# A change to a kernel

A Trainium2 kernel in raw Bass. Each change is traced through the code before it is run; then its result is given, and at the end why.

## The inputs

From the reference program:

~~~python
kernel_name = 'mk_flamingo_gated_d4_seqx_r8_2e169e'
~~~

The reference program's inputs, by name, type and shape:

~~~text
x: float32 [16, 56, 256]
ctx_2048: float32 [16, 1500, 256]
mask_BxSxS2_ff0: float32 [16, 56, 1500]
mask_1xSxS2_ff0: float32 [1, 56, 1500]
g_xattn: float32 [4]
g_ffn: float32 [4]
L0_ffn_w_gate_up: float32 [1408, 256]
L0_ffn_w_down: float32 [256, 704]
L1_xattn_Wq: float32 [256, 256]
L1_xattn_Wg: float32 [256, 256]
L1_xattn_bg: float32 [256]
L1_xattn_Wkv: float32 [512, 256]
L1_xattn_Wo: float32 [256, 256]
L1_ffn_ln1_w: float32 [256]
L1_ffn_ln2_w: float32 [256]
L1_ffn_Wq: float32 [256, 4096]
L1_ffn_Wk: float32 [256, 512]
L1_ffn_Wv: float32 [256, 512]
L1_ffn_Wo: float32 [4096, 256]
L1_ffn_Wr: float32 [256, 32]
L1_ffn_expert_bias: float32 [32]
L1_ffn_Wg: float32 [32, 256, 128]
L1_ffn_Wu: float32 [32, 256, 128]
L1_ffn_Wd: float32 [32, 128, 256]
L1_ffn_Wsg: float32 [256, 128]
L1_ffn_Wsu: float32 [256, 128]
L1_ffn_Wsd: float32 [128, 256]
L2_xattn_wq: float32 [256, 256]
L2_xattn_bq: float32 [256]
L2_xattn_wk: float32 [256, 256]
L2_xattn_bk: float32 [256]
L2_xattn_wv: float32 [256, 256]
L2_xattn_bv: float32 [256]
L2_xattn_wo: float32 [256, 256]
L2_xattn_bo: float32 [256]
L2_ffn_W_fc: float32 [1024, 256]
L2_ffn_W_proj: float32 [256, 1024]
L3_xattn_Wq: float32 [256, 2048]
L3_xattn_bq: float32 [2048]
L3_xattn_Wk: float32 [256, 512]
L3_xattn_bk: float32 [512]
L3_xattn_Wv: float32 [256, 512]
L3_xattn_bv: float32 [512]
L3_xattn_Wo: float32 [2048, 256]
L3_xattn_qn_w: float32 [128]
L3_xattn_kn_w: float32 [128]
L3_ffn_expert_bias: float32 [8]
L3_ffn_gate_w: float32 [8, 256]
L3_ffn_w1: float32 [8, 128, 256]
L3_ffn_w2: float32 [8, 256, 128]
L3_ffn_w3: float32 [8, 128, 256]
L3_ffn_sw1: float32 [128, 256]
L3_ffn_sw2: float32 [256, 128]
L3_ffn_sw3: float32 [128, 256]
~~~

## The kernel

This version passes the check below. Parts that the changes do not touch are left out, as marked.

~~~python
from contextlib import ExitStack
import numpy as np
import concourse.bass as bass
from concourse import mybir
F32 = mybir.dt.float32
BF16 = mybir.dt.bfloat16
F32R = mybir.dt.float32r
ALU = mybir.AluOpType
ACT = mybir.ActivationFunctionType
AX = mybir.AxisListType
B, SQ, D, SK = 16, 56, 256, 1500
PAIRS = B // 2
SLOT = 64
TOKENS = B * SQ
# ... lines 15 to 17 left out
THIRD = SK // 3
HEADS = 16
ROUND = 12582912.0
# ... lines 21 to 35 left out
    inv = 1.0 / np.float32(10000.0) ** (np.arange(0, 128, 2, dtype=np.float32) / np.float32(128))
# ... lines 37 to 41 left out
class Tally:
    def __init__(self):
        self.n = 0
    def __call__(self):
        self.n += 1
        return self.n
class Stage:
    def __init__(self, nc, ctx, name, sems, kept="", side=None):
        self.nc, self.ctx, self.name, self.side = nc, ctx, name, side
# ... lines 51 to 55 left out
    def sb(self, name, shape, dt=F32):
        return self.ctx.enter_context(self.nc.sbuf_tensor(f"{self.name}_{name}", shape, dt, side=self.side))
    def ps(self, name, shape, dt=F32):
        return self.ctx.enter_context(self.nc.psum_tensor(f"{self.name}_{name}", shape, dt))
# ... lines 60 to 62 left out
        for n, after in zip(nums, nums[1:] + [None]):
# ... lines 64 to 69 left out
    def __init__(self, nc, ctx, name, weights, side=None):
        self.ctx = ctx
        self.st = Stage(nc, ctx, name, "weights_in", side=side)
# ... lines 73 to 95 left out
def every_row(source):
    return source.unsqueeze(0).to_broadcast([128, source.shape[0]])
# ... lines 98 to 115 left out
def spread(col, shape):
    return col.unsqueeze(2).to_broadcast([col.shape[0], col.shape[1], shape])
# ... lines 118 to 123 left out
    def __init__(self, st, i=""):
# ... lines 125 to 135 left out
    v.tensor_scalar(ln.var[:, :], ln.mv[:, 1:2], 1e-5, None, ALU.add).then_inc(s["var_ready"], 1)
# ... lines 137 to 140 left out
def layernorm_vector(v, s, step, ln, x_tile, n=0):
# ... lines 142 to 145 left out
    g.tensor_tensor(ln.rstd[:, :], ln.var[:, :], minus_half[:, 0:1], ALU.pow).then_inc(s["rstd_ready"], 1)
def transpose_pair(pe, out_bank, src, ident):
    pe.transpose(out_bank[:, 0:128], src[:, 0:128], ident)
    return pe.transpose(out_bank[:, 128:256], src[:, 128:256], ident)
def quantise_vector(v, s, step, src, scratch, q, scale, inv):
    v.tensor_reduce(scale, src, AX.X, ALU.max, apply_absolute_value=True).then_inc(s["v"], 1)
    v.wait_ge(s["v"], step())
    v.tensor_scalar(scale, scale, 1.0 / 127.0, 1e-8, ALU.mult, ALU.max).then_inc(s["v"], 1)
    v.wait_ge(s["v"], step())
    v.reciprocal(inv, scale).then_inc(s["v"], 1)
    v.wait_ge(s["v"], step())
    v.tensor_scalar(scratch, src, inv, ROUND, ALU.mult, ALU.add).then_inc(s["v"], 1)
    v.wait_ge(s["v"], step())
    v.tensor_scalar(scratch, scratch, ROUND, 127.0, ALU.subtract, ALU.min).then_inc(s["v"], 1)
    v.wait_ge(s["v"], step())
    v.tensor_scalar(q, scratch, -127.0, None, ALU.max).then_inc(s["q_ready"], 1)
class Banks:
    def __init__(self, st, name, count):
        self.tiles = [st.ps(f"{name}{j}", [128, 512]) for j in range(count)]
        self.filled_sems = [st.sem[f"filled_{name}{j}"] for j in range(count)]
        self.copied_sems = [st.sem[f"copied_{name}{j}"] for j in range(count)]
        self.order = {}
# ... lines 168 to 232 left out
def head_attention(nc, core, kind, w, gate):
    RING = 32
    with ExitStack() as ctx:
        st = Stage(nc, ctx, f"xh{kind}",
                   "stored v here high_done low_done q_high q_low keys_high "
                   "var_ready rstd_ready xn_ready q_ready q_rows neg_max exp_done weighed oT_ready divided added "
                   "ctx_in parts_out values_in0 values_in1 mask_in0 mask_in1 "
                   + bank_sems("s", 4) + " " + bank_sems("t", 3) + " " + bank_sems("o", 1))
        s = st.sem
        sb, tb, ob = Banks(st, "s", 4), Banks(st, "t", 3), Banks(st, "o", 1)
# ... lines 243 to 245 left out
        ctxT = st.sb("ctxT", [128, 2, SK])
# ... lines 247 to 257 left out
        row = st.sb("row", [128, D])
        mask = [st.sb(f"mask{i}", [128, SK if kind == 2 else 2 * THIRD]) for i in range(2 if kind == 2 else 1)]
        if kind == 2:
            keys_high, keys_low = (st.sb(n, [128, 2, SK], F32R) for n in ("keys_high", "keys_low"))
            wkvT_high, wkvT_low = (st.sb(n, [128, 2, 2, D], F32R) for n in ("wkvT_high", "wkvT_low"))
            wqT, woT = st.sb("wqT", [128, 2, D], BF16), st.sb("woT", [128, 2, D], BF16)
# ... lines 264 to 270 stand in the diff
        plan = heads_plan(kind)
        for op, at in plan:
# ... lines 273 to 288 left out
            if op in ("Y", "Y2", "Y3"):
# ... lines 290 to 302 stand in the diff
                    n = 0
                    def load(dst, src):
                        nonlocal n
                        n += 1
                        sy.dma_start(dst, src).then_inc(b["load"], 16)
# ... lines 308 to 334 stand in the diff
                        v.tensor_copy(mask[0][:, 2 * THIRD - SQ:2 * THIRD], c[:, C_ADD0:C_ADD0 + SQ]).then_inc(b["padded"], 1)
# ... lines 336 to 370 stand in the diff
            @block.sync
            def _(sy):
                def context_here(b):
                    if b < B:
                        sy.wait_ge(s["ctx_in"], 16 * (b + 1))
                        sy.sem_inc(s["here"], 1)
# ... lines 377 to 403 left out
            def _(pe):
# ... lines 405 to 424 left out
                def make_values(b, low, high):
                    for i in range(low, high):
                        bank, filled = sb.take(pe, ("v", b, i))
                        for j in range(2):
                            n = 2 * i + j
                            at = slice(n * KC, (n + 1) * KC)
                            parts = [pair for k in range(2) for pair in split_parts(
# ... lines 432 to 519 left out
            def _(v):
# ... lines 521 to 584 left out
                for op, m in plan:
# ... lines 586 to 597 left out
                    elif op == "K":
                        b, h = m
                        for j in range(3):
# ... lines 601 to 603 left out
                            v.scalar_tensor_tensor(out=keys_low[:, h, cols], in0=bank[:, 0:THIRD], scalar=bk_col[:, h:h + 1],
                                                   in1=whole(keys_high[:, h, cols]), op0=ALU.add,
                                                   op1=ALU.subtract).then_inc(copied, 1)
                    elif op == "QB":
                        v.wait_ge(s["q_high"], 2 * m + 2)
                        source = ln.xnT[:, :, :].rearrange("p k (b q) -> p (k b) q", b=2)
                        for h in range(2):
                            high, low = (x[m % 2][:, :, :, h, :].rearrange("p k b q -> p (k b) q") for x in (queries_high, queries_low))
                            v.scalar_tensor_tensor(out=low, in0=source, scalar=c[:, C_PAIR + h:C_PAIR + h + 1], in1=whole(high),
# ... lines 613 to 619 stand in the diff
                            bank, copied = sb.get(v, ("v", m[0], i))
# ... lines 621 to 626 left out
                    elif op == "X":
# ... lines 628 to 648 left out
            def _(a):
                def copy_pair(key, dst, bf=False):
                    bank, copied = sb.get(a, key)
                    src = bank[:, 0:128].bitcast(BF16) if bf else bank[:, 0:D]
# ... lines 653 to 728 left out
        st = Stage(nc, ctx, "xq", "v made var_ready rstd_ready xn_ready w_high w_low squared summed norm_ready scaled "
                                  "q_high q_low stored0 stored1 ctx_in padded mask_in " + bank_sems("s", 4) + " " + bank_sems("t", 4), side="right")
        s = st.sem
        sb, tb = Banks(st, "s", 4), Banks(st, "t", 4)
# ... lines 733 to 740 left out
        wq, bq_all = early.tensors["wq"], early.tensors["bq_all"]
# ... lines 742 to 881 left out
                        a.activation(parts[name][0][:, :, :], early.tensors[name][:, :, :], ACT.Copy).then_inc(s["w_high"], 1)
# ... lines 883 to 913 left out
        to, last = (b + i // 4, 1 - i // 4), (b, i // 4)
# ... lines 915 to 928 left out
        parts = {name: [weights.sb(f"{name}_{part}", [128, 2, 512], F32R) for part in ("high", "low")] for name in ("wk", "wv")}
        ctx_high, ctx_low = (weights.sb(n, [128, 2, SK], F32R) for n in ("ctx_high", "ctx_low"))
        mask = weights.sb("mask", [128, SK])
# ... lines 932 to 934 left out
        st = Stage(nc, ctx, "xg",
                   "made q_in0 q_in1 parts_in0 parts_in1 parts_in2 squared summed norm_ready scaled keys_high "
                   "neg_max exp_done recip p_ready weighed "
                   + bank_sems("s", 4) + " " + bank_sems("t", 3) + " " + bank_sems("o", 1))
        s = st.sem
        sb, tb, ob = Banks(st, "s", 4), Banks(st, "t", 3), Banks(st, "o", 1)
# ... lines 941 to 953 left out
        wo, bk_all = kept.tensors["wo"], kept.tensors["bk_all"]
        bv_col, kn_w = core.column("x3_bv"), core.column("x3_kn")
        plan = grouped_plan()
        for op, at in plan:
# ... lines 958 to 1225 left out
    v.tensor_reduce(scale, src, AX.X, ALU.max, apply_absolute_value=True).then_inc(s["v"], 1)
# ... lines 1227 to 1237 left out
def ffn_int8(nc, core, w, gate):
    INNER, TILES = 704, 8
    WIDE, HALF = 2 * INNER, INNER // 2
    UPS, DOWNS = chunks_of(WIDE), chunks_of(INNER)
    NU, ND = len(UPS), len(DOWNS)
    with ExitStack() as ctx:
        st = Stage(nc, ctx, "f0", "load scaled stored v up_ints down_ints q_ready var_ready rstd_ready xn_ready "
                                  "silu_done hidden most_copied added " + bank_sems("s", 4) + " " + bank_sems("t", 2) + " " + bank_sems("y", 1),
                   kept="up_scales down_scales")
        s = st.sem
        sb, tb, yb = Banks(st, "s", 4), Banks(st, "t", 2), Banks(st, "y", 1)
# ... lines 1249 to 1252 left out
        w_scale, w_inv = st.sb("w_scale", [128, NU + 2]), st.sb("w_inv", [128, NU + 2])
        up_all, down_all = st.sb("up_all", [128, WIDE]), st.sb("down_all", [128, D])
        scale, inv = st.sb("scale", [128, 2 * TILES]), st.sb("inv", [128, 2 * TILES])
        work = st.sb("work", [128, INNER])
        hidden, y = st.sb("hidden", [128, INNER]), st.sb("y", [128, D])
# ... lines 1258 to 1264 left out
            def _(sy):
                sy.dma_start(ups[:, :, :], w["gate_up"].rearrange("(k p) n -> p k n", p=128)).then_inc(s["load"], 16)
                sy.dma_start(downs[:, :, :], w["down"].rearrange("(k p) n -> p k n", p=128)).then_inc(s["load"], 16)
                for i, (first, last, columns, dst, arrived) in enumerate(((0, NU, WIDE, up_all, "up_scales"), (NU, NU + 2, D, down_all, "down_scales"))):
                    cols = slice(128 * first, 128 * first + columns)
                    sy.wait_ge(s["scaled"], i + 1)
                    sy.dma_start(w["scales"][cols].rearrange("(k p) -> p k", p=128), w_scale[:, first:last],
                                 allow_slow_non_contiguous=True).then_inc(s["stored"], 16)
                    sy.wait_ge(s["stored"], 16 * (i + 1))
                    sy.dma_start(dst[:, :], w["scales"][cols].unsqueeze(0).to_broadcast([128, columns])).then_inc(s[arrived], 16)
            @block.vector
            def _(v):
                step = Tally()
                v.wait_ge(s["load"], 32)
                quantise_many(v, s, step, ups[:, :, :], ups_int[:, :, :], w_scale[:, 0:NU], w_inv[:, 0:NU], s["up_ints"])
                quantise_many(v, s, step, downs[:, :, :], downs_int[:, :, :], w_scale[:, NU:NU + 2], w_inv[:, NU:NU + 2],
                              s["down_ints"])
# ... lines 1282 to 1385 left out
                            v.tensor_tensor(hidden[:, :], silu[u % 2][:, :], b_part[u % 2][:, :], ALU.mult).then_inc(s["hidden"], 1)
# ... lines 1387 to 1425 left out
                def _(g):
                    for op, u in plan:
                        if op == "norm":
                            ln = lns[u % 2]
                            layernorm_pool(g, s, ln, core.minus_half, u)
                            g.wait_ge(s["rstd_ready"], u + 1)
# ... lines 1432 to 1439 left out
        u, at = m // tile, m % tile
# ... lines 1441 to 1448 left out
def linear_attention(nc, core, w, gate, ahead):
    HV = D + 1
    PAIR = NKC // 2
    with ExitStack() as ctx:
        st = Stage(nc, ctx, "x1", "load keys_load ones weights_high low_weights high_done low_done var_ready rstd_ready xn_ready exp_q exp_g "
                                  "q_feature g_ready v exp_k cut_k kv_done taken kv_cut gated ctx_in0 ctx_in1 rows_in0 rows_in1 "
                   + bank_sems("s", 3) + " " + bank_sems("o", 4) + " " + bank_sems("t", 1))
        s = st.sem
        sb, ob, tb = Banks(st, "s", 3), Banks(st, "o", 4), Banks(st, "t", 1)
# ... lines 1458 to 1460 left out
        ctxT = [st.sb(f"ctxT{b}", [128, 2, SK]) for b in range(2)]
        ctx_rows = [st.sb(f"ctx_rows{b}", [KC, NKC, HV]) for b in range(2)]
        wqT, wgT, woT = (st.sb(n, [128, 2, D]) for n in ("wqT", "wgT", "woT"))
        wkvT = st.sb("wkvT", [128, 2, 2 * D])
# ... lines 1465 to 1490 left out
        with nc.Block() as block:
# ... lines 1492 to 1597 left out
            def _(v):
# ... lines 1599 to 1635 left out
                def divide(b):
# ... lines 1637 to 1640 left out
                    view = bank[r, 0:272].rearrange("p (h n) -> p h n", h=2)
# ... lines 1642 to 1734 left out
            def _(g):
                for op, m in plan:
                    if op == "L":
                        layernorm_pool(g, s, ln, core.minus_half, m)
                    elif op == "P":
                        g.wait_ge(s["exp_k"], m + 1)
                        g.tensor_scalar(k_exp[m % 4][:, :], k_exp[m % 4][:, :], 1.0, None, ALU.min).then_inc(s["cut_k"], 1)
        st.reset()
# ... lines 1743 to 1760 stand in the diff
        relu, hidden = ([st.sb(f"{n}{i}", [128, HID]) for i in range(2)] for n in ("relu", "hidden"))
        hid_high, hid_low = ([st.sb(f"{n}{i}", [128, HID // 128, 128], F32R) for i in range(2)] for n in ("hid_high", "hid_low"))
        ms, rstd, gated = (st.sb(n, [128, TILES]) for n in ("ms", "h_rstd", "gated"))
# ... lines 1764 to 1814 stand in the diff
                        mm = pe.transpose(view[:, i * 128:(i + 1) * 128], proj[:, k * HID + i * 128:k * HID + (i + 1) * 128],
                                          core.ident_bf[:, :])
                    mm.then_inc(tb.filled_sems[k], 1)
            @block.scalar
            def _(a):
                for i in range(8):
                    j, n = i % 4, i // 4
                    a.wait_ge(sb.filled_sems[j], n + 1)
                    a.activation(fcT[:, :, i * 128:(i + 1) * 128],
                                 sb.tiles[j][:, 0:128].bitcast(BF16).rearrange("p (k n) -> p k n", k=2),
                                 ACT.Copy).then_inc(sb.copied_sems[j], 1)
                for k in range(2):
                    a.wait_ge(tb.filled_sems[k], 1)
                    a.activation(projT[:, :, k * 128:(k + 1) * 128],
                                 tb.tiles[k][:, :].bitcast(BF16).rearrange("p (i n) -> p i n", i=8),
                                 ACT.Copy).then_inc(tb.copied_sems[k], 1)
# ... lines 1831 to 1948 left out
                def _(g):
                    for op, u in plan:
                        if op == "norm":
                            layernorm_pool(g, s, lns[u % 2], core.minus_half, u)
                            g.wait_ge(s["rstd_ready"], u + 1)
                        elif op == "turn":
                            g.wait_ge(s["ms_ready"], u + 1)
                            g.tensor_tensor(rstd[:, u:u + 1], ms[:, u:u + 1], core.minus_half[:, 0:1], ALU.pow).then_inc(s["h_rstd"], 1)
                            g.wait_ge(s["h_rstd"], u + 1)
# ... lines 1958 to 1960 left out
        self.experts, self.k, self.bias, self.normalise = experts, k, bias, normalise
# ... lines 1962 to 1998 left out
def store_weights(sy, s, t, router, dram, before=0):
# ... lines 2000 to 2011 left out
        ahead = [("V", u + 1, 0)] + [("R", u + 1, i) for i in range(9)] if u + 1 < tiles else []
        behind = [("A", u - 1, i) for i in range(4)] if u else []
        late = {n: [(op, u - 1, 0)] for n, op in ((0, "H2"), (1, "H3"), (2, "H1"), (4, "H4"), (7, "H5"))} if u else {}
        early = dict(zip(range(5), [[op] for op in norm(u + 2)] + [[("PT", u + 2, 0)]])) if u + 2 < tiles else {}
# ... lines 2016 to 2021 left out
        ahead = ahead[some:]
# ... lines 2023 to 2030 left out
def transformer_front(nc, core, w, residual, tokT, ahead):
    NH, KV, HD, TILES = 32, 4, 128, 8
    GROUPS = 1 + NH // 4
    with ExitStack() as ctx:
        st = Stage(nc, ctx, "f1a", "made v normed var_ready rstd_ready xn_ready squared ms_ready h_rstd h_ready half_done "
                                   "cos_done swapped turned rope masked exp_done p_ready routed x2_ready tok_ready stored "
                   + bank_sems("s", 4) + " " + bank_sems("t", 3) + " " + bank_sems("a", 1))
        s = st.sem
        sb, tb, ab = Banks(st, "s", 4), Banks(st, "t", 3), Banks(st, "a", 1)
# ... lines 2040 to 2044 left out
        wq, wo, wk, wv, wr, bias_all = (ahead.tensors[k] for k in ("wq", "wo", "wk", "wv", "wr", "bias_all"))
# ... lines 2046 to 2065 left out
            def _(sy):
                ahead.begin(sy)
                ahead.wait(sy)
            @block.vector
            def _(v):
                for tile in probs:
                    v.memset(tile[:, :, :, :], 0.0).then_inc(s["made"], 1)
                v.memset(outT[:, :, :, :], 0.0).then_inc(s["made"], 1)
# ... lines 2074 to 2100 left out
                def _(sy):
                    for u in range(TILES):
                        tb.copied(sy, ("wT", u))
                        store_weights(sy, s, t * TILES + u, router, w["f1_weights"], u)
# ... lines 2105 to 2355 left out
def router_front(nc, core, w, tokT):
    TILES = 8
    with ExitStack() as ctx:
# ... lines 2359 to 2367 left out
            def _(sy):
                sy.dma_start(wr[:, :, :], w["f3_gateT"].rearrange("(k p) n -> p k n", p=128)).then_inc(s["load"], 16)
                sy.dma_start(bias_all[:, :], w["L3_ffn_expert_bias"].unsqueeze(0).to_broadcast([128, 8])).then_inc(s["load"], 16)
                sy.wait_ge(s["load"], 32)
# ... lines 2372 to 2376 left out
        with nc.Fori(0, PAIRS // TILES) as t:
            with nc.Block() as block:
                @block.sync
                def _(sy):
                    for u in range(TILES):
                        tb.copied(sy, ("route", u))
                        store_weights(sy, s, t * TILES + u, router, w["f3_weights"], u)
# ... lines 2384 to 2421 left out
                def _(a):
                    for op, u in plan:
# ... lines 2424 to 2435 left out
                        elif op == "route":
                            if u:
                                a.wait_ge(s["stored"], 16 * u)
                            a.activation(router.weightsT[:, :], bank[0:8, 0:128], ACT.Copy).then_inc(copied, 1)
                @block.gpsimd
                def _(g):
                    for op, u in plan:
                        if op == "norm":
# ... lines 2444 to 2454 stand in the diff
        sums = [[st.ps(f"sum{o}{h}", [128, 512]) for h in range(2)] for o in range(2)]
# ... lines 2456 to 2459 left out
        wgu_high, wgu_low = ([st.sb(f"{n}{i}", [128, 2, 2 * 128], F32R) for i in range(3)] for n in ("wgu_high", "wgu_low"))
        wd_high, wd_low = ([st.sb(f"{n}{i}", [128, D], F32R) for i in range(3)] for n in ("wd_high", "wd_low"))
        tok_high, tok_low = (st.sb(n, [128, 2, TOKENS], F32R) for n in ("tok_high", "tok_low"))
        a_part = [st.sb(f"a_part{i}", [128, HALF]) for i in range(2)]
        b_part = [st.sb(f"b_part{i}", [128, HALF]) for i in range(2)]
# ... lines 2465 to 2470 stand in the diff
            sb.number(("a", n), ("b", n))
        sb.number(*[("y", i) for i in range(PAIRS)])
        def arrived(eng, x):
# ... lines 2474 to 2483 stand in the diff
                        sy.wait_ge(s["wgu_low"], x - RING + 1)
                        sy.wait_ge(s["wd_low"], x - RING + 1)
                        sb.copied(sy, ("b", 2 * (x - RING) + 1))
                    sy.dma_start(wgu[i][:, :, :], wgu_dram[e].rearrange("(k p) n -> p k n", p=128)).then_inc(arrives, 16)
# ... lines 2488 to 2493 stand in the diff
                    x, h = jobs[n]
                    pe.wait_ge(s["wgu_low"], x + 1)
                    half = slice(h * HALF, (h + 1) * HALF)
                    for m, key in enumerate((("a", n), ("b", n))):
                        bank, filled = sb.take(pe, key)
                        cols = slice(m * 128, (m + 1) * 128)
                        pairs = [pair for k in range(2) for pair in split_parts(
                            wgu_high[x % 3][:, k, cols], wgu_low[x % 3][:, k, cols], tok_high[:, k, half], tok_low[:, k, half])]
# ... lines 2502 to 2538 left out
            def _(v):
                def wgu_parts(x):
                    v.wait_ge(s["wgu_high"], x + 1)
                    v.tensor_tensor(wgu_low[x % 3][:, :, :], wgu[x % RING][:, :, :], whole(wgu_high[x % 3][:, :, :]),
                                    ALU.subtract).then_inc(s["wgu_low"], 1)
                def wd_parts(x):
                    v.wait_ge(s["wd_high"], x + 1)
                    v.tensor_tensor(wd_low[x % 3][:, :], wd[x % RING][:, :], whole(wd_high[x % 3][:, :]), ALU.subtract).then_inc(s["wd_low"], 1)
# ... lines 2547 to 2552 stand in the diff
                    v.tensor_tensor(tok_low[:, k, :], token_columns(k), whole(tok_high[:, k, :]), ALU.subtract).then_inc(s["tok_low"], 1)
                wd_parts(0)
                v.memset(yT[:, :, :, :, :], 0.0).then_inc(s["padded"], 1)
                for n, (x, h) in enumerate(jobs):
                    part = slice(h * HALF, (h + 1) * HALF)
# ... lines 2558 to 2563 left out
                    if n >= 2:
                        v.wait_ge(s["act_ready"], n - 1)
                    if scale_gate and x:
                        bank, done = sb.get(v, ("a", n))
                        v.tensor_tensor(a_part[n % 2][:, :], bank[:, 0:HALF], weight[x % RING][:, part], ALU.mult).then_inc(done, 1)
                    bank, done = sb.get(v, ("b", n))
                    if x:
# ... lines 2571 to 2576 stand in the diff
                    v.scalar_tensor_tensor(out=core.x[:, i, :], in0=bank[:, 0:D], scalar=core.gates[:, gate:gate + 1],
                                           in1=core.x[:, i, :], op0=ALU.mult, op1=ALU.add).then_inc(done, 1)
            @block.scalar
            def _(a):
                def wgu_parts(x):
# ... lines 2582 to 2584 left out
                    a.activation(wgu_high[x % 3][:, :, :], wgu[x % RING][:, :, :], ACT.Copy).then_inc(s["wgu_high"], 1)
# ... lines 2586 to 2622 left out
            def _(g):
                for n, (x, h) in enumerate(jobs):
                    g.wait_ge(s["silu_done"], n + 1)
                    sb.copied(g, ("b", n))
                    if n >= 2:
# ... lines 2628 to 2639 stand in the diff
        router_front(nc, core, w, tokT)
        experts(nc, core, "f3b", gate, tokT, None, w["f3_w13T"], w["f3_w2T"], w["f3_weights"], 8, True)
COLUMNS = {"f1_ln1": ("L1_ffn_ln1_w", 2), "f1_ln2": ("L1_ffn_ln2_w", 2),
           "x2_bk": ("L2_xattn_bk", 2), "x2_bv": ("L2_xattn_bv", 2), "x3_bv": ("L3_xattn_bv", 4),
# ... lines 2644 to 2657 left out
def program(nc, A, out, scratch, stages):
    with ExitStack() as ctx:
# ... lines 2660 to 2665 stand in the diff
            s = st.sem
            with nc.Block() as block:
                @block.sync
                def _(sy):
                    sy.dma_start(core.consts[:, :], A["consts"]).then_inc(s["load"], 16)
                    sy.dma_start(core.columns[:, :], A["columns"]).then_inc(s["load"], 16)
                    sy.dma_start(core.gates[:, :], A["gates"]).then_inc(s["load"], 16)
                    sy.dma_start(core.x[:, :, :], A["x"].rearrange("t p n -> p t n")).then_inc(s["load"], 16)
                @block.vector
                def _(v):
                    v.memset(core.minus_half[:, :], -0.5).then_inc(s["made"], 1)
                    v.memset(core.minus_one[:, :], -1.0).then_inc(s["made"], 1)
                @block.scalar
                def _(a):
                    a.wait_ge(s["load"], 64)
                    a.activation(core.ident_bf[:, :], core.consts[:, C_IDENT:C_IDENT + 128], ACT.Copy).then_inc(s["made"], 1)
                    a.activation(core.gates[:, :], core.gates[:, :], ACT.Tanh).then_inc(s["made"], 1)
            st.reset()
        if "x0" in stages:
            head_attention(nc, core, 0, {"ctxT": A["ctxT"], "ctx": A["ctx"]}, 0)
        if "f0" in stages:
            ffn_int8(nc, core, {"gate_up": A["L0_ffn_w_gate_up"], "down": A["L0_ffn_w_down"], "scales": scratch["f0_scales"]}, 4)
        with ExitStack() as after:
            ahead = front_weights(nc, after, A) if "f1" in stages else None
            if "x1" in stages:
# ... lines 2691 to 2708 stand in the diff
            token_moe(nc, core, {**A, **scratch}, 7)
        with ExitStack() as last:
            st = Stage(nc, last, "last", "written")
            with nc.Block() as block:
                @block.sync
                def _(sy):
                    sy.dma_start(out.rearrange("t p n -> p t n"), core.x[:, :, :]).then_inc(st.sem["written"], 16)
                    sy.wait_ge(st.sem["written"], 16)
# ... lines 2717 to 2742 left out
def kernel(**inputs):
# ... lines 2744 to 2747 left out
    A = {k: nc.dram_tensor(k, v.shape, mybir.dt.from_np(v.dtype), kind="ExternalInput").ap() for k, v in arrays.items()}
    scratch = {"f0_scales": nc.dram_tensor("f0_scales", (13 * 128,), F32, kind="Internal").ap(),
               "x2_scales": nc.dram_tensor("x2_scales", (2 * D,), F32, kind="Internal").ap(),
               "f1_weights": nc.dram_tensor("f1_weights", (32, B * SQ), F32, kind="Internal").ap(),
               "f3_weights": nc.dram_tensor("f3_weights", (8, B * SQ), F32, kind="Internal").ap()}
# ... lines 2753 to 2757 left out
~~~

## The check

Each version is built for the chip and then run in the instruction-level simulator with its race detector on. The run must end, and the outputs must be finite and agree with the reference within bounds. A version can fail by a data race, a semaphore race, a deadlock, NaN or inf, wrong values, a read of memory that it has not written, or a refusal by the build. The simulator fills memory that was never written with NaN and refuses most reads of bytes that still belong to an earlier tile. The race detector takes semaphore waits and drains, with what follows from them, as order. Queue order serves between TensorE's matmuls and transposes, except in the row-tile case below; on another engine it does not order a compute instruction's write after an earlier compute instruction's read, whatever the distance. It also counts as data races, when nothing orders them, two engines on one PSUM bank and 32-partition quadrant, reads included; two matmuls from different row tiles of one tiling mode into one bank and quadrant; and two Pool instructions in which different Q7 cores both read or both write the same 16 partitions, the cores being counted from each operand's start partition. A wait on an engine's compute instruction covers its earlier compute instructions. Most reads of SBUF or PSUM bytes last written under another tensor's name are refused, padding included.

## Change 1, to the kernel above

~~~diff
--- before.py
+++ after.py
@@ -264,7 +264,6 @@
             xq = st.sb("xq", [128, D], BF16)
             xqT = st.sb("xqT", [128, 2, 128], BF16)
             scale, inv = st.sb("scale", [128, 1]), st.sb("inv", [128, 1])
-            w_scale = st.sb("w_scale", [128, 4])
             sq_all, so_all = st.sb("sq_all", [128, D]), st.sb("so_all", [128, D])
             bq_all, bo_all, bv_all = st.sb("bq_all", [128, D]), st.sb("bo_all", [128, D]), st.sb("bv_all", [128, D])
             bk_col = core.column("x2_bk")
@@ -290,13 +289,11 @@
                 sb.number(({"Y": "o", "Y2": "oqT", "Y3": "y"}[op], at))
         quantised = {key: n + 1 for n, key in enumerate(key for key in plan if key[0] in ("LE", "Y"))}
         with ExitStack() as setup:
-            before = Stage(nc, setup, f"xw{kind}", "load w_ready padded filled copied q_ready v scales_done w_high low_done")
+            before = Stage(nc, setup, f"xw{kind}", "load ints_in padded filled copied w_high low_done")
             b = before.sem
             if kind == 2:
                 wkvT = setup.enter_context(nc.sbuf_tensor("xh2_wkvT", [128, 2, 2, D], F32))
-                wq_row = setup.enter_context(nc.sbuf_tensor("xh2_wq_row", [128, 2, D], F32))
-                wo_row = setup.enter_context(nc.sbuf_tensor("xh2_wo_row", [128, 2, D], F32))
-                w_int = setup.enter_context(nc.sbuf_tensor("xh2_w_int", [128, D], BF16))
+                w_int = setup.enter_context(nc.sbuf_tensor("xh2_w_int", [128, 2, 2, D], BF16))
             with nc.Block() as block:
                 @block.sync
                 def _(sy):
@@ -308,27 +305,19 @@
                     if kind == 0:
                         sy.dma_start(ctxT[:, :, :], w["ctxT"][0]).then_inc(s["ctx_in"], 16)
                     if kind == 2:
-                        load(wq_row[:, :, :], w["wq"].rearrange("(k p) n -> p k n", p=128))
-                        load(wo_row[:, :, :], w["wo"].rearrange("(k p) n -> p k n", p=128))
-                        sy.wait_ge(b["load"], 16 * n)
-                        sy.sem_inc(b["w_ready"], 1)
+                        sy.dma_start(w_int[:, :, :, :].rearrange("p i k n -> p i (k n)"),
+                                     w["ints"][0:2].rearrange("i p n -> p i n")).then_inc(b["ints_in"], 16)
                         for i, name in enumerate(("wkT", "wvT")):
                             load(wkvT[:, i, :, :], w[name].rearrange("(k p) n -> p k n", p=128))
                         sy.dma_start(ctxT[:, :, :], w["ctxT"][0]).then_inc(s["ctx_in"], 16)
+                        sy.dma_start(sq_all[:, :], every_row(w["scales"][0:D])).then_inc(s["stored"], 16)
+                        sy.dma_start(so_all[:, :], every_row(w["scales"][D:2 * D])).then_inc(s["stored"], 16)
                         load(bq_all[:, :], every_row(w["bq"]))
                         load(bo_all[:, :], every_row(w["bo"]))
                         load(bv_all[:, :], every_row(w["bv"]))
                     sy.wait_ge(b["load"], 16 * n)
-                    if kind == 2:
-                        sy.wait_ge(b["scales_done"], 1)
-                        sy.dma_start(w["scales"].rearrange("(k p) -> p k", p=128), w_scale[:, :],
-                                     allow_slow_non_contiguous=True).then_inc(s["stored"], 16)
-                        sy.wait_ge(s["stored"], 16)
-                        sy.dma_start(sq_all[:, :], every_row(w["scales"][0:D])).then_inc(s["stored"], 16)
-                        sy.dma_start(so_all[:, :], every_row(w["scales"][D:2 * D])).then_inc(s["stored"], 16)
                 @block.vector
                 def _(v):
-                    step = Tally()
                     v.memset(outT[:, :, :], 0.0).then_inc(b["padded"], 1)
                     if kind == 0:
                         v.memset(mask[0][:, 0:2 * THIRD - SQ], 0.0).then_inc(b["padded"], 1)
@@ -336,35 +325,25 @@
                     else:
                         for tile in mask:
                             v.memset(tile[:, :], 0.0).then_inc(b["padded"], 1)
-                        v.wait_ge(b["w_ready"], 1)
-                        for i, (src, k) in enumerate(((wq_row, 0), (wq_row, 1), (wo_row, 0), (wo_row, 1))):
-                            if i:
-                                v.wait_ge(b["filled"], i)
-                            quantise_vector(v, b, step, src[:, k, :], src[:, k, :], w_int[:, :],
-                                            w_scale[:, i:i + 1], inv[:, 0:1])
-                            v.wait_ge(b["q_ready"], i + 1)
-                        v.sem_inc(b["scales_done"], 1)
                         v.wait_ge(b["w_high"], 1)
                         v.tensor_tensor(wkvT_low[:, :, :, :], wkvT[:, :, :, :], whole(wkvT_high[:, :, :, :]),
                                         ALU.subtract).then_inc(b["low_done"], 1)
                 if kind == 2:
                     @block.tensor
                     def _(pe):
-                        view = sb.tiles[0][:, 0:128].bitcast(BF16)
+                        pe.wait_ge(b["ints_in"], 16)
                         for i in range(4):
-                            pe.wait_ge(b["q_ready"], i + 1)
-                            if i:
-                                pe.wait_ge(b["copied"], i)
-                            transpose_pair(pe, view, w_int, core.ident_bf[:, :]).then_inc(b["filled"], 1)
+                            transpose_pair(pe, sb.tiles[i][:, 0:128].bitcast(BF16), w_int[:, i // 2, i % 2, :],
+                                           core.ident_bf[:, :]).then_inc(b["filled"], 1)
                     @block.scalar
                     def _(a):
-                        view = sb.tiles[0][:, 0:128].bitcast(BF16).rearrange("p (k n) -> p k n", k=2)
+                        a.wait_ge(b["load"], 16 * 2)
+                        a.activation(wkvT_high[:, :, :, :], wkvT[:, :, :, :], ACT.Copy).then_inc(b["w_high"], 1)
                         for i in range(4):
+                            view = sb.tiles[i][:, 0:128].bitcast(BF16).rearrange("p (k n) -> p k n", k=2)
                             a.wait_ge(b["filled"], i + 1)
                             a.activation((wqT, woT)[i // 2][:, :, (i % 2) * 128:(i % 2 + 1) * 128], view,
                                          ACT.Copy).then_inc(b["copied"], 1)
-                        a.wait_ge(b["load"], 16 * 7)
-                        a.activation(wkvT_high[:, :, :, :], wkvT[:, :, :, :], ACT.Copy).then_inc(b["w_high"], 1)
             before.reset()
         soft = [st.sb(f"soft{i}", [128, SK]) for i in range(8)]
         with nc.Block() as block:
@@ -613,7 +592,7 @@
                                                    op0=ALU.mult, op1=ALU.subtract).then_inc(s["q_low"], 1)
                     elif op == "Q2":
                         if m == 0:
-                            v.wait_ge(s["stored"], 48)
+                            v.wait_ge(s["stored"], 32)
                         scaled_product(("q", m), sq_all, bq_all, s["q_rows"])
                     elif op == "V":
                         for i in range(m[1] + 1, m[2], 2):
@@ -1743,18 +1722,14 @@
 def ffn_ternary(nc, core, w, gate, ahead):
     HID, GROUP, TILES = 1024, 64, 8
     with ExitStack() as ctx:
-        st = Stage(nc, ctx, "f2", "load v ints var_ready rstd_ready xn_ready x_high turned hidden summed ms_ready "
+        st = Stage(nc, ctx, "f2", "load proj_load v var_ready rstd_ready xn_ready x_high turned hidden summed ms_ready "
                                   "h_rstd " + bank_sems("s", 4) + " " + bank_sems("t", 2) + " " + bank_sems("y", 2))
         s = st.sem
         sb, tb, yb = Banks(st, "s", 4), Banks(st, "t", 2), Banks(st, "y", 2)
         ident = core.consts[:, C_IDENT:C_IDENT + 128]
         lns = [LayernormBuffers(st, i) for i in range(2)]
         NG = 2 * HID // GROUP
-        row = {"fc": st.sb("fc_row", [128, NG, GROUP]), "proj": st.sb("proj_row", [128, NG, GROUP])}
-        short = {k: st.sb(f"{k}_bf", [128, NG, GROUP], BF16) for k in row}
-        tern = {k: st.sb(f"{k}_tern", [128, NG, GROUP], BF16) for k in row}
-        mean, inv = st.sb("mean", [128, NG]), st.sb("inv", [128, NG])
-        mean_bf = st.sb("mean_bf", [128, NG], BF16)
+        tern = {k: st.sb(f"{k}_tern", [128, NG, GROUP], BF16) for k in ("fc", "proj")}
         fcT, projT = st.sb("fcT", [128, 2, HID], F32R), st.sb("projT", [128, HID // 128, D], F32R)
         xn_high, xn_low = ([st.sb(f"{n}{i}", [128, 2, 128], F32R) for i in range(2)] for n in ("xn_high", "xn_low"))
         junk = st.sb("junk", [128, HID])
@@ -1764,51 +1739,25 @@
         with nc.Block() as block:
             @block.sync
             def _(sy):
-                sy.dma_start(row["fc"][:, :, :].rearrange("p g n -> p (g n)").rearrange("p (k n) -> p k n", k=8),
-                             w["fc"].rearrange("(k p) n -> p k n", p=128)).then_inc(s["load"], 16)
-                sy.dma_start(row["proj"][:, :, :].rearrange("p g n -> p (g n)").rearrange("p (k n) -> p k n", k=2),
-                             w["proj"].rearrange("(k p) n -> p k n", p=128)).then_inc(s["load"], 16)
+                for i, (k, arrives) in enumerate((("fc", "load"), ("proj", "proj_load"))):
+                    sy.dma_start(tern[k][:, :, :].rearrange("p g n -> p (g n)").rearrange("p (c n) -> p c n", n=512),
+                                 w["ternary"][2 + 4 * i:6 + 4 * i].rearrange("c p n -> p c n")).then_inc(s[arrives], 16)
                 if ahead is not None:
                     ahead.begin(sy)
-                sy.wait_ge(s["load"], 32)
-            @block.vector
-            def _(v):
-                step = Tally()
-                v.wait_ge(s["load"], 32)
-                for k in ("fc", "proj"):
-                    f, h = row[k][:, :, :], short[k][:, :, :]
-                    v.tensor_copy(h, f).then_inc(s["v"], 1)
-                    v.wait_ge(s["v"], step())
-                    v.tensor_reduce(mean[:, :], h, AX.X, ALU.add, apply_absolute_value=True).then_inc(s["v"], 1)
-                    v.wait_ge(s["v"], step())
-                    v.tensor_scalar(mean_bf[:, :], mean[:, :], 1.0 / GROUP, None, ALU.mult).then_inc(s["v"], 1)
-                    v.wait_ge(s["v"], step())
-                    v.tensor_scalar(mean_bf[:, :], mean_bf[:, :], 1e-8, None, ALU.max).then_inc(s["v"], 1)
-                    v.wait_ge(s["v"], step())
-                    v.reciprocal(inv[:, :], mean_bf[:, :]).then_inc(s["v"], 1)
-                    v.wait_ge(s["v"], step())
-                    v.tensor_tensor(h, h, spread(inv[:, :], GROUP), ALU.mult).then_inc(s["v"], 1)
-                    v.wait_ge(s["v"], step())
-                    v.tensor_scalar(f, h, ROUND, None, ALU.add).then_inc(s["v"], 1)
-                    v.wait_ge(s["v"], step())
-                    v.tensor_scalar(f, f, ROUND, 1.0, ALU.subtract, ALU.min).then_inc(s["v"], 1)
-                    v.wait_ge(s["v"], step())
-                    v.tensor_scalar(f, f, -1.0, None, ALU.max).then_inc(s["v"], 1)
-                    v.wait_ge(s["v"], step())
-                    v.tensor_tensor(tern[k][:, :, :], f, spread(mean_bf[:, :], GROUP), ALU.mult).then_inc(s["ints"], 1)
-                    v.wait_ge(s["ints"], 1 if k == "fc" else 2)
+                sy.wait_ge(s["load"], 16)
+                sy.wait_ge(s["proj_load"], 16)
             @block.tensor
             def _(pe):
                 fc = tern["fc"][:, :, :].rearrange("p g n -> p (g n)")
                 proj = tern["proj"][:, :, :].rearrange("p g n -> p (g n)")
-                pe.wait_ge(s["ints"], 1)
+                pe.wait_ge(s["load"], 16)
                 for i in range(8):
                     j, n = i % 4, i // 4
                     if n:
                         pe.wait_ge(sb.copied_sems[j], n)
                     transpose_pair(pe, sb.tiles[j][:, 0:128].bitcast(BF16), fc[:, i * D:(i + 1) * D],
                                    core.ident_bf[:, :]).then_inc(sb.filled_sems[j], 1)
-                pe.wait_ge(s["ints"], 2)
+                pe.wait_ge(s["proj_load"], 16)
                 for k in range(2):
                     view = tb.tiles[k][:, :].bitcast(BF16)
                     for i in range(8):
@@ -2444,11 +2393,13 @@
                             layernorm_pool(g, s, lns[u % 2], core.minus_half, u)
                             g.wait_ge(s["rstd_ready"], u + 1)
             st.reset()
-def experts(nc, core, name, gate, tokT, residual, wgu_dram, wd_dram, weights_dram, count, scale_gate):
+def experts(nc, core, name, gate, tokT, residual, wgu_dram, wd_dram, weights_dram, count, scale_gate, later=None):
     HALF = TOKENS // 2
     RING, LAG = 6, 2
+    INTS, CHUNKS, GROUP = 2, 10, 64
     with ExitStack() as ctx:
-        st = Stage(nc, ctx, name, "tok_high tok_low padded wgu_high wgu_low wd_high wd_low silu_done act_ready act_high act_low "
+        st = Stage(nc, ctx, name, "later_in0 later_in1 later_v later_ready later_out tok_high tok_low padded wgu_high wgu_low wd_high wd_low "
+                                  "silu_done act_ready act_high act_low "
                                   "down_done summed drained " + bank_sems("s", 4) + " " + " ".join(f"weights_in{i}" for i in range(RING)))
         s = st.sem
         sb = Banks(st, "s", 4)
@@ -2465,6 +2416,12 @@
         act = [st.sb(f"act{i}", [128, HALF]) for i in range(2)]
         act_high, act_low = ([st.sb(f"{n}{i}", [128, HALF], F32R) for i in range(2)] for n in ("act_high", "act_low"))
         yT = st.sb("yT", [128, 2, PAIRS, 2, SLOT])
+        if later is not None:
+            later_row = [st.sb(f"later_row{i}", [128, 512]) for i in range(2)]
+            later_short = st.sb("later_short", [128, 512], BF16)
+            later_done = [st.sb(f"later_done{i}", [128, 512], BF16) for i in range(2)]
+            later_scale, later_inv = st.sb("later_scale", [128, 2 * INTS]), st.sb("later_inv", [128, 8])
+            later_mean, later_mean_bf = st.sb("later_mean", [128, 8]), st.sb("later_mean_bf", [128, 8], BF16)
         order = [count] + list(range(count))
         jobs = [(x, h) for x in range(count + 1) for h in range(2)]
         for n in range(len(jobs)):
@@ -2474,10 +2431,39 @@
             eng.wait_ge(s[f"weights_in{x % RING}"], 16 * sum(2 if e == 0 else 3 for e in range(x % RING, x + 1, RING)))
         def token_columns(k):
             return tokT[:, k, :, :, :].rearrange("p t b q -> p (t b q)")
+        def later_piece(n):
+            return ((n - 4) // 6, (n - 4) % 6 // 2) if later is not None and 4 <= n < 4 + 6 * CHUNKS and n % 2 == 0 else (None, None)
         with nc.Block() as block:
             @block.sync
             def _(sy):
+                def later_load(t):
+                    if t < INTS:
+                        src = w_later[("wq", "wo")[t]].rearrange("(k p) n -> p k n", p=128)
+                        dst = later_row[t % 2][:, :].rearrange("p (k n) -> p k n", k=2)
+                    elif t < INTS + 4:
+                        at = 2 * (t - INTS)
+                        src = w_later["fc"].rearrange("(k p) n -> p k n", p=128)[:, at:at + 2, :]
+                        dst = later_row[t % 2][:, :].rearrange("p (k n) -> p k n", k=2)
+                    else:
+                        k, at = divmod(t - INTS - 4, 2)
+                        src = w_later["proj"].rearrange("(k p) n -> p k n", p=128)[:, k, at * 512:(at + 1) * 512]
+                        dst = later_row[t % 2][:, :]
+                    sy.dma_start(dst, src).then_inc(s[f"later_in{t % 2}"], 16)
+                def later_store(t):
+                    sy.wait_ge(s["later_ready"], t + 1)
+                    sy.dma_start(later["made"][t], later_done[t % 2][:, :]).then_inc(s["later_out"], 16)
+                    if t == INTS - 1:
+                        sy.dma_start(later["scales"].rearrange("(k p) -> p k", p=128), later_scale[:, :],
+                                     allow_slow_non_contiguous=True).then_inc(s["later_out"], 16)
+                    if t + 2 < CHUNKS:
+                        later_load(t + 2)
+                w_later = later
                 for x, e in enumerate(order):
+                    if later is not None and x == 2:
+                        later_load(0)
+                        later_load(1)
+                    if later is not None and x >= 11 and (x - 11) % 3 == 0:
+                        later_store((x - 11) // 3)
                     i = x % RING
                     arrives = s[f"weights_in{i}"]
                     if x >= RING:
@@ -2488,6 +2474,10 @@
                     sy.dma_start(wd[i][:, :], wd_dram[e]).then_inc(arrives, 16)
                     if x:
                         sy.dma_start(weight[i][:, :], weights_dram[e:e + 1, :].to_broadcast([128, TOKENS])).then_inc(arrives, 16)
+                if later is not None:
+                    for t in range((len(order) - 12) // 3 + 1, CHUNKS):
+                        later_store(t)
+                    sy.wait_ge(s["later_out"], 16 * (CHUNKS + 1))
             @block.tensor
             def _(pe):
                 def up(n):
@@ -2547,6 +2537,41 @@
                 def act_parts(n):
                     v.wait_ge(s["act_high"], n + 1)
                     v.tensor_tensor(act_low[n % 2][:, :], act[n % 2][:, :], whole(act_high[n % 2][:, :]), ALU.subtract).then_inc(s["act_low"], 1)
+                step = Tally()
+                def settled(mm):
+                    mm.then_inc(s["later_v"], 1)
+                    v.wait_ge(s["later_v"], step())
+                def integers(t, piece):
+                    f, q = (x[t % 2][:, :].rearrange("p (k n) -> p k n", k=2) for x in (later_row, later_done))
+                    cols = slice(2 * t, 2 * t + 2)
+                    if piece == 0:
+                        v.wait_ge(s[f"later_in{t % 2}"], 16 * (t // 2 + 1))
+                        settled(v.tensor_reduce(later_scale[:, cols], f, AX.X, ALU.max, apply_absolute_value=True))
+                        settled(v.tensor_scalar(later_scale[:, cols], later_scale[:, cols], 1.0 / 127.0, 1e-8, ALU.mult, ALU.max))
+                        settled(v.reciprocal(later_inv[:, 0:2], later_scale[:, cols]))
+                    elif piece == 1:
+                        for k in range(2):
+                            settled(v.tensor_scalar(f[:, k, :], f[:, k, :], later_inv[:, k:k + 1], ROUND, ALU.mult, ALU.add))
+                    else:
+                        settled(v.tensor_scalar(f, f, ROUND, 127.0, ALU.subtract, ALU.min))
+                        v.tensor_scalar(q, f, -127.0, None, ALU.max).then_inc(s["later_ready"], 1)
+                def ternary(t, piece):
+                    f, h, q = (x[:, :].rearrange("p (g n) -> p g n", n=GROUP) for x in (later_row[t % 2], later_short, later_done[t % 2]))
+                    if piece == 0:
+                        v.wait_ge(s[f"later_in{t % 2}"], 16 * (t // 2 + 1))
+                        settled(v.tensor_copy(h, f))
+                        settled(v.tensor_reduce(later_mean[:, :], h, AX.X, ALU.add, apply_absolute_value=True))
+                        settled(v.tensor_scalar(later_mean_bf[:, :], later_mean[:, :], 1.0 / GROUP, None, ALU.mult))
+                    elif piece == 1:
+                        settled(v.tensor_scalar(later_mean_bf[:, :], later_mean_bf[:, :], 1e-8, None, ALU.max))
+                        settled(v.reciprocal(later_inv[:, :], later_mean_bf[:, :]))
+                        settled(v.tensor_tensor(h, h, spread(later_inv[:, :], GROUP), ALU.mult))
+                        settled(v.tensor_scalar(f, h, ROUND, None, ALU.add))
+                    else:
+                        settled(v.tensor_scalar(f, f, ROUND, 1.0, ALU.subtract, ALU.min))
+                        settled(v.tensor_scalar(f, f, -1.0, None, ALU.max))
+                        v.wait_ge(s["later_out"], 16 * t)
+                        v.tensor_tensor(q, f, spread(later_mean_bf[:, :], GROUP), ALU.mult).then_inc(s["later_ready"], 1)
                 wgu_parts(0)
                 for k in range(2):
                     v.wait_ge(s["tok_high"], k + 1)
@@ -2571,6 +2596,9 @@
                         v.tensor_tensor(b_part[n % 2][:, :], bank[:, 0:HALF], weight[x % RING][:, part], ALU.mult).then_inc(done, 1)
                     else:
                         v.tensor_copy(b_part[n % 2][:, :], bank[:, 0:HALF]).then_inc(done, 1)
+                    t, piece = later_piece(n)
+                    if t is not None:
+                        (integers if t < INTS else ternary)(t, piece)
                 act_parts(len(jobs) - 1)
                 for i in range(PAIRS):
                     bank, done = sb.get(v, ("y", i))
@@ -2628,12 +2656,12 @@
                         g.wait_ge(s["act_low"], n - 1)
                     g.tensor_tensor(act[n % 2][:, :], a_part[n % 2][:, :], b_part[n % 2][:, :], ALU.mult).then_inc(s["act_ready"], 1)
         st.reset()
-def transformer_moe(nc, core, w, gate, ahead):
+def transformer_moe(nc, core, w, gate, ahead, later):
     with ExitStack() as ctx:
         residual = ctx.enter_context(nc.sbuf_tensor("f1_residual", [128, PAIRS, D], F32))
         tokT = ctx.enter_context(nc.sbuf_tensor("f1_tokT", [128, 2, PAIRS, 2, SQ], F32))
         transformer_front(nc, core, w, residual, tokT, ahead)
-        experts(nc, core, "f1b", gate, tokT, residual, w["f1_wgu"], w["f1_wd"], w["f1_weights"], 32, False)
+        experts(nc, core, "f1b", gate, tokT, residual, w["f1_wgu"], w["f1_wd"], w["f1_weights"], 32, False, later)
 def token_moe(nc, core, w, gate):
     with ExitStack() as ctx:
         tokT = ctx.enter_context(nc.sbuf_tensor("f3_tokT", [128, 2, PAIRS, 2, SQ], F32))
@@ -2660,6 +2688,8 @@
         def sb(name, shape, dt=F32):
             return ctx.enter_context(nc.sbuf_tensor(name, shape, dt))
         core = Core(sb)
+        later = {"wq": A["L2_xattn_wq"], "wo": A["L2_xattn_wo"], "fc": A["L2_ffn_W_fc"], "proj": A["L2_ffn_W_proj"],
+                 "scales": scratch["x2_scales"], "made": nc.dram_tensor("later_made", (10, 128, 512), BF16, kind="Internal").ap()}
         parts = nc.dram_tensor("ctx_parts", (2, B, 128, 2, SK), F32, kind="Internal").ap()
         with ExitStack() as first:
             st = Stage(nc, first, "first", "load made")
@@ -2691,18 +2721,18 @@
                 linear_attention(nc, core, {"ctxT": A["ctxT"], "ctx": A["ctx"], "WqT": A["x1_WqT"], "WgT": A["x1_WgT"], "bg": A["L1_xattn_bg"],
                                             "WkvT": A["x1_WkvT"], "WoT": A["x1_WoT"]}, 1, ahead)
             if "f1" in stages:
-                transformer_moe(nc, core, {**A, **scratch}, 5, ahead)
+                transformer_moe(nc, core, {**A, **scratch}, 5, ahead, later)
                 ahead.end()
         if "x2" in stages:
-            head_attention(nc, core, 2, {"parts": parts, "ctxT": A["ctxT"], "mask": A["mask_BxSxS2_ff0"], "bv": A["L2_xattn_bv"], "wq": A["L2_xattn_wq"],
-                                          "wkT": A["x2_wkT"], "wvT": A["x2_wvT"], "wo": A["L2_xattn_wo"],
+            head_attention(nc, core, 2, {"parts": parts, "ctxT": A["ctxT"], "mask": A["mask_BxSxS2_ff0"], "bv": A["L2_xattn_bv"], "ints": later["made"],
+                                          "wkT": A["x2_wkT"], "wvT": A["x2_wvT"],
                                           "bq": A["L2_xattn_bq"], "bo": A["L2_xattn_bo"], "scales": scratch["x2_scales"]}, 2)
         with ExitStack() as after:
             kept = kept_weights(nc, after, A) if "x3" in stages else None
             before = after.enter_context(ExitStack())
             early = early_weights(nc, before, A) if "x3" in stages else None
             if "f2" in stages:
-                ffn_ternary(nc, core, {"fc": A["L2_ffn_W_fc"], "proj": A["L2_ffn_W_proj"]}, 6, early)
+                ffn_ternary(nc, core, {"ternary": later["made"]}, 6, early)
             if "x3" in stages:
                 grouped_attention(nc, core, {"parts": parts, "mask": A["mask_1xSxS2_ff0"]}, 3, early, kept)
         if "f3" in stages:
~~~

### Trace

1. The hunks, in order.
 - `head_attention` allocations: `w_scale` goes; `before`'s semaphores become `load ints_in padded filled copied w_high low_done`; `w_int` becomes `[128, 2, 2, D]`, and the two row buffers go.
 - Its setup block: sync loads `w_int` from DRAM, moves the two scale loads ahead of the three bias loads and drops `w_ready`; Vector's quantisation goes; TensorE transposes into banks s0 to s3; ScalarE waits `load` at 32 and casts first.
 - `Q2`: `stored` 48 becomes 32.
 - `ffn_ternary`: fp32 rows and the Vector block go; `tern` is loaded on `load` and `proj_load`.
 - `experts`: `later_*` buffers and semaphores, sync loads and stores, Vector pieces, a tail drain.
 - Callers: `later_made` (10, 128, 512) BF16 and its arguments.

2. Layout of `later_made`. Chunks 0 and 1 hold wq and wo, each as k by 256. Chunks 2 to 5 hold fc, two row blocks each. Chunks 6 to 9 come from `divmod(t - INTS - 4, 2)`, giving (0,0), (0,1), (1,0), (1,1) of proj. The readers take `[0:2]`, `[2:6]` and `[6:10]`. Four chunks of 512 make 2048 = NG 32 * 64. `later_scale[:, 2t:2t+2]` fills columns 0 to 3 in the order wq, wo, which matches `scales[0:D]` and `scales[D:2D]`. Group size 64 divides 512. Values and shapes agree.

3. Are all pieces run and stored? `later_piece` gives chunk t at n = 4+6t, 6+6t and 8+6t. The last is n = 62, below 66 jobs. Sync stores at x = 11, 14, ..., 32, which is t = 0 to 7. The tail is `range((33 - 12) // 3 + 1, 10)` = 8, 9. `later_out` receives ten stores plus the scales store, 11*16 = 176, and the closing wait is 16*(10+1) = 176. That is the full count, so the DRAM bytes are landed before later stages read them.

4. Can sync and Vector block each other? Chunk 2, piece 0 stands at n=16 (x=8) and needs load 2, issued at sync x=11 after store 0. Reaching there needs iteration 10's ring wait, `wgu_low` >= 5 and b job 9, all earlier than n=16; store 0 needs `later_ready` 1 from n=8. Middle trip t=5: piece 0 is at n=34 (x=17), and load 5 is issued at x=20 after iteration 19, which needs b job 27. Last trip t=9: piece 0 is at n=58 (x=29), and load 9 comes with store 7 at x=32, after iteration 31, which needs b job 51. For the final pieces, t=2 at n=20 needs 32 on `later_out`; store 1 stands at x=14, reachable after b job 15. No cycle.

5. Reuse of `later_row`. Load t+2 follows `later_ready` >= t+1, whose increment sits on the last instruction reading that row, and a wait on an engine's compute instruction covers its earlier compute instructions. Slots have their own `later_in0` and `later_in1`, with one load outstanding each. The `settled` waits order every in-place step, and the next chunk's small buffers are overwritten only after settled instructions that follow the last read. Closed by `v.wait_ge(s["later_v"], step())`.

6. Reuse of `later_done`. Ternary t writes slot t%2, so store t-2 must have read it. Ahead of that write stands `v.wait_ge(s["later_out"], 16 * t)`. Sync issues store 0, then at x=14 store 1 and the scales store, all with `.then_inc(s["later_out"], 16)`, and never waits on `later_out` between them. At t=2 the wait is for 32 while up to 48 can be coming. Which stores does 32 prove? The Trainium skill's DMA page says completion is not FIFO per issuing engine, and that two DMAs in flight on one semaphore can fill each other's count. Either store 1 or the scales store can bring the count to 32, so it does not tell which of the two has landed.

7. Does anything order store 1 against the scales store? Sync gives only issue order: it waits `later_ready`, not the stores. At t=3 the wait is 48; stores 0, 1, 2 and scales can total 64. At t=9 the wait is 144 against up to 160. The same gap of 16 between wait and total repeats for every ternary chunk. At t=2 the wait can be met by different increments.

8. Setup of `head_attention`, kind 2. `load` is incremented by wkT, wvT, bq, bo and bv, five DMAs making 80, issued with no wait between. ScalarE does `a.wait_ge(b["load"], 16 * 2)` and then reads `wkvT`. Before, sync waited for the first two loads before issuing the rest, and ScalarE waited 16*7, the whole total. Now bq and bo can make 32 while wkT or wvT is still landing. The three bias loads are smaller (1 KiB per row). A second wait with the same defect.

9. The rest of that block. `ints_in` 16 covers `w_int`; TensorE writes four separate banks, and ScalarE reads each after `filled` i+1, so no bank is shared at one time. `stored` has exactly two DMAs before `Q2`'s 32. `low_done` still follows `w_high`. No fault there.

10. `ffn_ternary`: TensorE waits `load` 16 and `proj_load` 16, one DMA on each; `tern` is BF16 as the transpose output view is. The removed Vector block had no other signalling than `v` and `ints`, whose TensorE waits are replaced. Closed.

11. Space: `experts` grows by 4096 + 1024 + 2048 bytes and under 150 more per partition. The total cannot be formed from the printed lines. Vector takes SBUF operands of at most two streams, all starting at partition 0, so the new operands are legal.

12. Weighing. No deadlock or wrong layout is found. The first fault in program order is the partial wait on shared `later_out` in `f1b`; the partial wait on `load` in `xh2` setup follows. Both are waits that several in-flight DMAs can satisfy in different combinations, on any schedule where the detector considers DMA completions unordered. The ambiguous semaphore count is the form expected to be reported first.

Verdict before the run: it fails with a semaphore race (chance of passing: 6 in 100).

### Result

The version failed with a semaphore race.

~~~text
SemaphoreRace: DVE (I-21036) waits for semaphore $143 f1b_later_out >= 32, which can be met by SP (I-19125) (incremented it to 32) and also by SP (I-19126) (incremented it to 48): on hardware the wait may pass after either.
~~~

## Trying a fix

Step 6 found this: Vector's `f1b_later_out >= 32` before chunk 2 counts store 0 plus either I-19125 or I-19126, store 1 or the scales store. Each slot needs its own count, the scales another; step 8's `load` wait is mended likewise.

~~~diff
--- before.py
+++ after.py
@@ -290,5 +290,5 @@
         quantised = {key: n + 1 for n, key in enumerate(key for key in plan if key[0] in ("LE", "Y"))}
         with ExitStack() as setup:
-            before = Stage(nc, setup, f"xw{kind}", "load ints_in padded filled copied w_high low_done")
+            before = Stage(nc, setup, f"xw{kind}", "load kv_in ints_in padded filled copied w_high low_done")
             b = before.sem
             if kind == 2:
@@ -309,5 +309,5 @@
                                      w["ints"][0:2].rearrange("i p n -> p i n")).then_inc(b["ints_in"], 16)
                         for i, name in enumerate(("wkT", "wvT")):
-                            load(wkvT[:, i, :, :], w[name].rearrange("(k p) n -> p k n", p=128))
+                            sy.dma_start(wkvT[:, i, :, :], w[name].rearrange("(k p) n -> p k n", p=128)).then_inc(b["kv_in"], 16)
                         sy.dma_start(ctxT[:, :, :], w["ctxT"][0]).then_inc(s["ctx_in"], 16)
                         sy.dma_start(sq_all[:, :], every_row(w["scales"][0:D])).then_inc(s["stored"], 16)
@@ -338,5 +338,5 @@
                     @block.scalar
                     def _(a):
-                        a.wait_ge(b["load"], 16 * 2)
+                        a.wait_ge(b["kv_in"], 16 * 2)
                         a.activation(wkvT_high[:, :, :, :], wkvT[:, :, :, :], ACT.Copy).then_inc(b["w_high"], 1)
                         for i in range(4):
@@ -2399,5 +2399,5 @@
     INTS, CHUNKS, GROUP = 2, 10, 64
     with ExitStack() as ctx:
-        st = Stage(nc, ctx, name, "later_in0 later_in1 later_v later_ready later_out tok_high tok_low padded wgu_high wgu_low wd_high wd_low "
+        st = Stage(nc, ctx, name, "later_in0 later_in1 later_v later_ready later_out0 later_out1 scales_out tok_high tok_low padded wgu_high wgu_low wd_high wd_low "
                                   "silu_done act_ready act_high act_low "
                                   "down_done summed drained " + bank_sems("s", 4) + " " + " ".join(f"weights_in{i}" for i in range(RING)))
@@ -2452,8 +2452,8 @@
                 def later_store(t):
                     sy.wait_ge(s["later_ready"], t + 1)
-                    sy.dma_start(later["made"][t], later_done[t % 2][:, :]).then_inc(s["later_out"], 16)
+                    sy.dma_start(later["made"][t], later_done[t % 2][:, :]).then_inc(s[f"later_out{t % 2}"], 16)
                     if t == INTS - 1:
                         sy.dma_start(later["scales"].rearrange("(k p) -> p k", p=128), later_scale[:, :],
-                                     allow_slow_non_contiguous=True).then_inc(s["later_out"], 16)
+                                     allow_slow_non_contiguous=True).then_inc(s["scales_out"], 16)
                     if t + 2 < CHUNKS:
                         later_load(t + 2)
@@ -2478,5 +2478,7 @@
                     for t in range((len(order) - 12) // 3 + 1, CHUNKS):
                         later_store(t)
-                    sy.wait_ge(s["later_out"], 16 * (CHUNKS + 1))
+                    for slot in range(2):
+                        sy.wait_ge(s[f"later_out{slot}"], 16 * (CHUNKS // 2))
+                    sy.wait_ge(s["scales_out"], 16)
             @block.tensor
             def _(pe):
@@ -2571,5 +2573,5 @@
                         settled(v.tensor_scalar(f, f, ROUND, 1.0, ALU.subtract, ALU.min))
                         settled(v.tensor_scalar(f, f, -1.0, None, ALU.max))
-                        v.wait_ge(s["later_out"], 16 * t)
+                        v.wait_ge(s[f"later_out{t % 2}"], 16 * (t // 2))
                         v.tensor_tensor(q, f, spread(later_mean_bf[:, :], GROUP), ALU.mult).then_inc(s["later_ready"], 1)
                 wgu_parts(0)
~~~

Before ternary chunk t, its slot has exactly t // 2 earlier stores; store t follows `later_ready`, hence the wait. Sync's last waits take five stores per slot and the scales store. `kv_in` receives only its two counted loads, and `load` still closes on its remaining three through `n`. No buffer grows. Two more semaphores in `experts`, one in the setup, and faults in left-out lines are the remaining risks; a pass is likely. Chance of passing: 87 in 100.

The patched version passed the check.

The run confirms that the patched version passes; it was not run on a chip. The patch cures the fault, adds no needless order and gives up no overlap. The `kv_in` hunk was not tested alone. The printed lines show no further place to mend.

## Why change 1 failed

The rule is from the Trainium skill's DMA page: DMAs in flight on one semaphore can fill each other's count, so a wait below their total names no particular DMA, unless those that it does not count are ordered after the landing of those that it counts. Before the change `later_done` did not exist, and the scales store was waited for in full before the next DMA on `stored`. ScalarE's wait for `wkvT` asked for the whole 16 * 7.

A chip can be harmed: ScalarE may read `wkvT` while wkT or wvT is still landing. How often this happens is not run.

The trace in hindsight. The forecast was right. Steps 6 and 7 decided it; 32 of 48, 48 of 64 and 144 of 160 recount correctly. The second fault of step 8 was in the failing version: `a.wait_ge(b["load"], 16 * 2)` asks for 32 of 80. No run reported it. The patched version lacks it: `kv_in` has two DMAs and the wait asks for 32. Step 4's absence of a cycle leaned on left-out Vector lines; the patched version, with the same schedule of loads and stores, supports it. Step 11 formed no space total, and the failing version reached the race check.

To carry over. When a change adds DMAs that share one semaphore, compare each wait's value with everything that may already be issued on it. A wait below that total proves no particular DMA, unless the increments that it does not count are ordered after those that it counts. A semaphore for each reused slot gives such a count without holding back the other slot's DMAs.
